# Bank-level handshake between the PE window sums and the DVE accumulation in `edge_stage`

A Trainium2 kernel in raw Bass, reviewed for correctness before it was run.

## The reference

~~~python
import numpy as np
import jax
import jax.numpy as jnp
def _softmax(x, axis=-1):
    return jax.nn.softmax(x, axis=axis)
def _gelu(x):
    return jax.nn.gelu(x, approximate=True)
def _silu(x):
    return jax.nn.silu(x)
def _sigmoid(x):
    return jax.nn.sigmoid(x)
def _layernorm(x, axis=-1, eps=1e-05):
    m = jnp.mean(x, axis=axis, keepdims=True)
    v = jnp.var(x, axis=axis, keepdims=True)
    return (x - m) / jnp.sqrt(v + eps)
def _scatter_add(tgt, idx, src, axis=0):
    return tgt.at[idx].add(src)
def _segment_sum(src, seg, n):
    return jax.ops.segment_sum(src, seg, n)
kernel_name = 'mk_gnn_ffn_d2_gnn_r8_3c0a08'
def setup_inputs(seed: int=0):
    np.random.seed(seed)
    _w = jnp.asarray
    def _rec_inputs():
        import jax
        import jax.numpy as jnp
        _gk = jax.random.key(seed)
        x = -0.0002117 + 1 * jax.random.normal(jax.random.fold_in(_gk, 1), (6250, 256), jnp.float32)
        _s = jax.random.randint(jax.random.fold_in(_gk, 2), (50000,), 0, 6250, jnp.int32)
        _d = jax.random.randint(jax.random.fold_in(_gk, 3), (50000,), 0, 6250, jnp.int32)
        _loop = jnp.arange(6250, dtype=jnp.int32)
        src = jnp.concatenate([_s, _d, _loop])
        dst = jnp.concatenate([_d, _s, _loop])
        _o = jnp.argsort(dst, stable=True)
        src = src[_o]
        dst = dst[_o]
        return (x, src, dst)
    x, src, dst = _rec_inputs()
    def _L0_gnn_setup():
        import jax, jax.numpy as jnp
        import numpy as np
        N = 12500
        E = 200000
        D = 256
        BN_EPS = 1e-05
        key = jax.random.key(seed)
        ks = jax.random.split(key, 6)
        node_feats = jax.random.normal(ks[0], (N, D), dtype=jnp.float32)
        src = jax.random.randint(ks[1], (E,), 0, N, dtype=jnp.int64)
        dst = jax.random.randint(ks[2], (E,), 0, N, dtype=jnp.int64)
        eps = jnp.zeros((1,), dtype=jnp.float32)
        W1 = jax.random.normal(ks[3], (D, 2 * D), dtype=jnp.float32) * (1.0 / np.sqrt(D))
        b1 = jnp.zeros((2 * D,), dtype=jnp.float32)
        W2 = jax.random.normal(ks[4], (2 * D, D), dtype=jnp.float32) * (1.0 / np.sqrt(2 * D))
        b2 = jnp.zeros((D,), dtype=jnp.float32)
        gamma = jnp.ones((D,), dtype=jnp.float32)
        beta = jnp.zeros((D,), dtype=jnp.float32)
        return {'node_feats': node_feats, 'src': src, 'dst': dst, 'eps': eps, 'W1': W1, 'b1': b1, 'W2': W2, 'b2': b2, 'gamma': gamma, 'beta': beta}
    _L0_gnn_all = _L0_gnn_setup()
    _L0_gnn_in = {k: v for k, v in _L0_gnn_all.items() if k in ('eps', 'W1', 'b1', 'W2', 'b2', 'gamma', 'beta')}
    del _L0_gnn_all
    def _L0_ffn_setup():
        import jax, jax.numpy as jnp
        import numpy as np
        N_EXPERTS = 8
        TOP_K = 2
        key = jax.random.key(seed)
        ks = jax.random.split(key, 5)
        B, T, C, E, H = (8, 256, 256, 8, 682)
        scale = 1.0 / np.sqrt(C)
        return {'x': jax.random.normal(ks[0], (B, T, C), dtype=jnp.float32), 'router_w': jax.random.normal(ks[1], (E, C), dtype=jnp.float32) * scale, 'w1': jax.random.normal(ks[2], (E, H, C), dtype=jnp.float32) * scale, 'w2': jax.random.normal(ks[3], (E, C, H), dtype=jnp.float32) * (1.0 / np.sqrt(H)), 'w3': jax.random.normal(ks[4], (E, H, C), dtype=jnp.float32) * scale}
    _L0_ffn_all = _L0_ffn_setup()
    _L0_ffn_in = {k: v for k, v in _L0_ffn_all.items() if k in ('router_w', 'w1', 'w2', 'w3')}
    del _L0_ffn_all
    def _L1_gnn_setup():
        import jax, jax.numpy as jnp
        import numpy as np
        N = 6250
        E = 100000
        DIN = 256
        DOUT = 256
        K = 3
        key = jax.random.key(seed)
        k1, k2, k3 = jax.random.split(key, 3)
        x = jax.random.normal(k1, (N, DIN), dtype=jnp.float32)
        edge_index = jax.random.randint(k2, (2, E), 0, N, dtype=jnp.int32)
        limit = float(np.sqrt(6.0 / (DIN + DOUT)))
        weight = jax.random.uniform(k3, (K + 1, DIN, DOUT), dtype=jnp.float32, minval=-limit, maxval=limit)
        bias = jnp.zeros((DOUT,), dtype=jnp.float32)
        return {'x': x, 'edge_index': edge_index, 'weight': weight, 'bias': bias}
    _L1_gnn_all = _L1_gnn_setup()
    _L1_gnn_in = {k: v for k, v in _L1_gnn_all.items() if k in ('weight', 'bias')}
    del _L1_gnn_all
    def _L1_ffn_setup():
        import math
        import jax, jax.numpy as jnp
        import numpy as np
        CAPACITY_FACTOR = 1.25
        key = jax.random.key(seed)
        ks = jax.random.split(key, 5)
        B, L, D, F, E = (8, 1024, 256, 1024, 8)
        h = jax.random.normal(ks[0], (B, L, D), dtype=jnp.float32)
        gate_w = jax.random.normal(ks[1], (D, E), dtype=jnp.float32) * 0.02
        gate_b = jnp.zeros((E,), dtype=jnp.float32)
        w1 = jax.random.normal(ks[2], (E, D, F), dtype=jnp.float32) * (1.0 / math.sqrt(D))
        b1 = jnp.zeros((E, F), dtype=jnp.float32)
        w2 = jax.random.normal(ks[3], (E, F, D), dtype=jnp.float32) * (1.0 / math.sqrt(F))
        b2 = jnp.zeros((E, D), dtype=jnp.float32)
        return {'h': h, 'gate_w': gate_w, 'gate_b': gate_b, 'w1': w1, 'b1': b1, 'w2': w2, 'b2': b2}
    _L1_ffn_all = _L1_ffn_setup()
    _L1_ffn_in = {k: v for k, v in _L1_ffn_all.items() if k in ('gate_w', 'gate_b', 'w1', 'b1', 'w2', 'b2')}
    del _L1_ffn_all
    return {'x': x, 'src': src, 'dst': dst, 'L0_gnn_eps': _L0_gnn_in['eps'], 'L0_gnn_W1': _L0_gnn_in['W1'], 'L0_gnn_b1': _L0_gnn_in['b1'], 'L0_gnn_W2': _L0_gnn_in['W2'], 'L0_gnn_b2': _L0_gnn_in['b2'], 'L0_gnn_gamma': _L0_gnn_in['gamma'], 'L0_gnn_beta': _L0_gnn_in['beta'], 'L0_ffn_router_w': _L0_ffn_in['router_w'], 'L0_ffn_w1': _L0_ffn_in['w1'], 'L0_ffn_w2': _L0_ffn_in['w2'], 'L0_ffn_w3': _L0_ffn_in['w3'], 'L1_gnn_weight': _L1_gnn_in['weight'], 'L1_gnn_bias': _L1_gnn_in['bias'], 'L1_ffn_gate_w': _L1_ffn_in['gate_w'], 'L1_ffn_gate_b': _L1_ffn_in['gate_b'], 'L1_ffn_w1': _L1_ffn_in['w1'], 'L1_ffn_b1': _L1_ffn_in['b1'], 'L1_ffn_w2': _L1_ffn_in['w2'], 'L1_ffn_b2': _L1_ffn_in['b2']}
def reference(x, src, dst, L0_gnn_eps, L0_gnn_W1, L0_gnn_b1, L0_gnn_W2, L0_gnn_b2, L0_gnn_gamma, L0_gnn_beta, L0_ffn_router_w, L0_ffn_w1, L0_ffn_w2, L0_ffn_w3, L1_gnn_weight, L1_gnn_bias, L1_ffn_gate_w, L1_ffn_gate_b, L1_ffn_w1, L1_ffn_b1, L1_ffn_w2, L1_ffn_b2):
    import jax
    import jax.numpy as jnp
    def _L0_gnn_ref(node_feats, src, dst, eps, W1, b1, W2, b2, gamma, beta):
        import jax, jax.numpy as jnp
        import numpy as np
        N = 12500
        E = 200000
        D = 256
        BN_EPS = 1e-05
        n = node_feats.shape[0]
        neigh = jax.ops.segment_sum(node_feats[src], dst, num_segments=n)
        h = (1.0 + eps) * node_feats + neigh
        h = jax.nn.relu(h @ W1 + b1) @ W2 + b2
        mean = jnp.mean(h, axis=0)
        var = jnp.mean(jnp.square(h - mean), axis=0)
        h = (h - mean) * jax.lax.rsqrt(var + BN_EPS) * gamma + beta
        return h
    def _L0_ffn_ref(x, router_w, w1, w2, w3):
        import jax, jax.numpy as jnp
        import numpy as np
        N_EXPERTS = 8
        TOP_K = 2
        B, T, C = x.shape
        flat = x.reshape(-1, C)
        logits = flat @ router_w.T
        probs = jax.nn.softmax(logits, axis=-1)
        topk_probs, topk_idx = jax.lax.top_k(probs, TOP_K)
        topk_probs = topk_probs / (jnp.sum(topk_probs, axis=-1, keepdims=True) + 1e-09)
        onehot = jax.nn.one_hot(topk_idx, N_EXPERTS, dtype=flat.dtype)
        gates = jnp.einsum('nk,nke->ne', topk_probs, onehot)
        h1 = jnp.einsum('nc,ehc->neh', flat, w1)
        h3 = jnp.einsum('nc,ehc->neh', flat, w3)
        h = jax.nn.silu(h1) * h3
        y = jnp.einsum('neh,ech->nec', h, w2)
        out = jnp.einsum('ne,nec->nc', gates, y)
        return out.reshape(B, T, C)
    def _L1_gnn_ref(x, edge_index, weight, bias):
        import jax, jax.numpy as jnp
        import numpy as np
        N = 6250
        E = 100000
        DIN = 256
        DOUT = 256
        K = 3
        num_nodes = x.shape[0]
        loops = jnp.arange(num_nodes, dtype=edge_index.dtype)
        row = jnp.concatenate([edge_index[0], loops])
        col = jnp.concatenate([edge_index[1], loops])
        deg = jax.ops.segment_sum(jnp.ones_like(row, dtype=x.dtype), row, num_segments=num_nodes)
        deg_inv_sqrt = jnp.where(deg > 0, jax.lax.rsqrt(jnp.maximum(deg, 1e-30)), 0.0)
        Lvals = -deg_inv_sqrt[row] * deg_inv_sqrt[col]
        Lvals = jnp.where(row == col, Lvals + 1.0, Lvals)
        def spmm(v):
            return jax.ops.segment_sum(Lvals[:, None] * v[col], row, num_segments=num_nodes)
        out = jnp.matmul(x, weight[0])
        Tx_0 = x
        Tx_1 = spmm(x)
        out = out + jnp.matmul(Tx_1, weight[1])
        for k in range(2, K + 1):
            Tx_2 = 2.0 * spmm(Tx_1) - Tx_0
            out = out + jnp.matmul(Tx_2, weight[k])
            Tx_0, Tx_1 = (Tx_1, Tx_2)
        return out + bias
    def _L1_ffn_ref(h, gate_w, gate_b, w1, b1, w2, b2):
        import math
        import jax, jax.numpy as jnp
        import numpy as np
        CAPACITY_FACTOR = 1.25
        B, L, D = h.shape
        E = gate_w.shape[1]
        T = B * L
        C = max(1, math.ceil(CAPACITY_FACTOR * T / E))
        x = h.reshape(T, D)
        logits = x @ gate_w + gate_b
        probs = jax.nn.softmax(logits, axis=-1)
        idx = jnp.argmax(probs, axis=-1)
        prb = jnp.take_along_axis(probs, idx[:, None], axis=1)[:, 0]
        one_hot = jax.nn.one_hot(idx, E, dtype=jnp.float32)
        pos = (jnp.cumsum(one_hot, axis=0) * one_hot).sum(-1).astype(jnp.int32) - 1
        kept = pos < C
        pos_safe = jnp.where(kept, pos, C)
        buf = jnp.zeros((E, C, D), dtype=h.dtype).at[idx, pos_safe].set(x, mode='drop')
        hmid = jax.nn.relu(jnp.einsum('ecd,edf->ecf', buf, w1) + b1[:, None, :])
        ybuf = jnp.einsum('ecf,efd->ecd', hmid, w2) + b2[:, None, :]
        pos_g = jnp.minimum(pos, C - 1)
        y_tok = ybuf[idx, pos_g] * (prb * kept)[:, None]
        y = y_tok.reshape(B, L, D)
        y = jnp.nan_to_num(y, nan=0.0, posinf=10000.0, neginf=-10000.0)
        return y
    edge_index = jnp.stack([src, dst])
    x = x + _L0_gnn_ref(_layernorm(x, axis=-1), src, dst, L0_gnn_eps, L0_gnn_W1, L0_gnn_b1, L0_gnn_W2, L0_gnn_b2, L0_gnn_gamma, L0_gnn_beta)
    x = x + _L0_ffn_ref(_layernorm(x, axis=-1)[None], L0_ffn_router_w, L0_ffn_w1, L0_ffn_w2, L0_ffn_w3)[0]
    x = x + _L1_gnn_ref(_layernorm(x, axis=-1), edge_index, L1_gnn_weight, L1_gnn_bias)
    x = x + _L1_ffn_ref(_layernorm(x, axis=-1)[None], L1_ffn_gate_w, L1_ffn_gate_b, L1_ffn_w1, L1_ffn_b1, L1_ffn_w2, L1_ffn_b2)[0]
    return x
_drawn_inputs = setup_inputs
def setup_inputs(seed=0):
    import zlib
    import numpy as np
    out = dict(_drawn_inputs(seed))
    spreads = {'L0_gnn_b1': (0.0, 0.1),
     'L0_gnn_b2': (0.0, 2.0),
     'L0_gnn_gamma': (1.0, 0.2),
     'L0_gnn_beta': (0.0, 0.1),
     'L1_gnn_bias': (0.0, 0.8),
     'L1_ffn_gate_b': (0.0, 0.8),
     'L1_ffn_b1': (0.0, 0.8),
     'L1_ffn_b2': (0.0, 2.0)}
    factors = {'L1_ffn_gate_w': 8.0, 'L1_ffn_w1': 8.0, 'L1_ffn_w2': 8.0}
    for name, (base, spread) in spreads.items():
        noise = np.random.default_rng([zlib.crc32(name.encode()), seed]).standard_normal(out[name].shape)
        drawn = base * np.exp(spread * noise) if base else spread * noise
        out[name] = jnp.asarray(drawn.astype(out[name].dtype))
    for name, factor in factors.items():
        out[name] = (out[name] * factor).astype(out[name].dtype)
    return out
~~~

## The kernel before

This version failed with a data race:

~~~text
PsumBankConflict: PSUM bank conflict (core 0): DVE READ(s0_p_sum) and the earlier PE WRITE(s0_p_sum) both use PSUM bank 0, partitions 0-31, and nothing orders them: the earlier instruction is PE instruction #997 and engine DVE is only synchronized with PE instructions through #995. Two engines may not access one 2048-byte PSUM bank within the same 32-partition quadrant at the same time, reads included and whether or not their bytes overlap (here partitions 0-127 on PE and 0-127 on DVE): the bank is one single-ported RAM per partition and the hardware does not arbitrate. On trn2 the NEFF runs to completion and NRT reports TRAINIUM_NC_ERROR_TYPE_PSUM_COLLISION (NRT_EXEC_COMPLETED_WITH_ERR, code 1004), a colliding read can return corrupted data and a colliding Activation or DVE write is mostly dropped; measured for every pairing of a PE write, an Activation read or write and a DVE read or write in one block, clean across quadrants and across banks. Order the two with a semaphore wait, or put them on different banks. (neuron-cc's scheduler fences such pairs, in a pass concourse does not run; Tile serializes the accesses to each PSUM bank.)
Prior Instruction I-2159 :  PE Matmult out=[dt.float32@s0_p_sum_set+384:[[2048, 128], [1, 128]]] in=[dt.float32@s0_hot_set+128:[[2048, 128], [1, 128]], dt.float32@s0_gath_set+384:[[4096, 128], [1, 128]]] start_tensor_calc=True stop_tensor_calc=True tile_size=(128, 128) tile_position=(0, 0)  update:S[s0_summed]++1
[cut]
~~~

Parts that the change does not touch are left out, as marked.

~~~python
import numpy as np
from contextlib import ExitStack
import concourse.bass as bass
from concourse import mybir
from concourse.alu_op_type import AluOpType as ALU
F32 = mybir.dt.float32
BF16 = mybir.dt.bfloat16
I32 = mybir.dt.int32
U32 = mybir.dt.uint32
ACT = mybir.ActivationFunctionType
AX = mybir.AxisListType
DVE_ENGINE = mybir.EngineType.DVE
PE_ENGINE = mybir.EngineType.PE
P = 128
N = 6250
D = 256
DH = D // P
NB = -(-N // P)
NP = NB * P
LAST = N - (NB - 1) * P
E_IN = 106250
G = 8
ET_IN = -(-E_IN // P)
ET = -(-(ET_IN + NB) // (2 * G)) * 2 * G
EP = ET * P
NG = ET // G
PAD_KEY = NP - 1
ACC_W = NP + P
HID = 512
NE = 8
H0 = 682
F1 = 1024
CAP = -(-125 * N // (100 * NE))
LN_EPS = 1e-5
CH = 512
CHUNKS = [(c, min(CH, NP - c)) for c in range(0, NP, CH)]
class Scope:
# ... lines 38 to 46 left out
    def sb(self, name, shape, dt):
        return self.ctx.enter_context(self.nc.sbuf_tensor(f"{self.tag}_{name}", shape, dt))
    def ps(self, name, shape, dt=F32):
        return self.ctx.enter_context(self.nc.psum_tensor(f"{self.tag}_{name}", shape, dt))
    def sem(self, name):
        self.sems.append(self.nc.alloc_semaphore(name=f"{self.tag}_{name}"))
# ... lines 53 to 84 left out
def ends_stage(nc, K, dst_p, src_p, dst_r, src_r, rows, by_dst, R):
    with Scope(nc, "end") as s:
# ... lines 87 to 100 left out
        loaded, rows_out, rows_ready, paired = (s.sem(n) for n in ("loaded", "rows_out", "rows_ready", "paired"))
        prep, started, col_ready, chain, summed = (s.sem(n) for n in ("prep", "started", "col_ready", "chain", "summed"))
        pieces = [(c, min(512, ET - c)) for c in range(0, ET, 512)]
        with nc.Block() as block:
# ... lines 105 to 124 left out
            def _(pe):
# ... lines 126 to 129 left out
                pe.wait_ge(chain, 6)
                nc.tensor.matmul(p_bad[:, :], K["ones"][:, :], bad[:, :], start=True, stop=True).then_inc(summed, 1)
            @block.vector
            def _(dve):
# ... lines 134 to 152 left out
                nc.vector.tensor_reduce(bad[:, :], high[:, :], AX.X, ALU.max).then_inc(chain, 1)
                dve.wait_ge(summed, 1)
                nc.vector.tensor_scalar(R["unsorted"][:, :], p_bad[:, :], 1.0, None, ALU.min).then_inc(chain, 1)
                dve.wait_ge(chain, 7)
# ... lines 157 to 162 left out
def counts_stage(nc, K, tag, which, key_p, other_p, R, when):
    deg = which == 1
    NH = 2 if deg else 1
    with Scope(nc, tag) as s:
# ... lines 167 to 184 left out
        with nc.Block() as block:
# ... lines 186 to 222 left out
                    nc.vector.tensor_scalar(degc[:, :], total[:, 0, :], 1.0, None, ALU.max).then_inc(cnt_done, 1)
                    dve.wait_ge(pre_done, 1)
                    for b in range(NB):
                        dve.wait_ge(chain, b + 1)
                        nc.vector.tensor_tensor(excl[:, b + 1:b + 2], excl[:, b:b + 1], p_tot[:, b:b + 1],
                                                ALU.add).then_inc(chain, 1)
                    dve.wait_ge(chain, NB + 1)
                    nc.vector.tensor_tensor(K["first"][:, which, :], excl[:, 0:NB], p_pre[:, :],
                                            ALU.add).then_inc(chain, 1)
                    if deg:
                        nc.vector.tensor_copy(K["nloop"][:, :], total[:, 1, :]).then_inc(cnt_done, 1)
                        dve.wait_ge(rooted, 1)
                        nc.vector.reciprocal(K["dis"][:, :], rdeg[:, :]).then_inc(chain, 1)
                        dve.wait_ge(chain, NB + 3)
                        nc.vector.tensor_tensor(rdeg[:, :], K["dis"][:, :], K["dis"][:, :], ALU.mult).then_inc(chain, 1)
                        dve.wait_ge(chain, NB + 4)
                        nc.vector.tensor_tensor(degc[:, :], rdeg[:, :], degc[:, :], ALU.mult).then_inc(chain, 1)
                        dve.wait_ge(chain, NB + 5)
                        nc.vector.tensor_scalar(rdeg[:, :], degc[:, :], -0.5, 1.5, ALU.mult, ALU.add).then_inc(chain, 1)
                        dve.wait_ge(chain, NB + 6)
                        nc.vector.tensor_tensor(K["dis"][:, :], rdeg[:, :], K["dis"][:, :], ALU.mult).then_inc(chain, 1)
                        dve.wait_ge(chain, NB + 7)
                        nc.vector.tensor_scalar(K["ndis"][:, :], K["dis"][:, :], -1.0, None, ALU.mult).then_inc(chain, 1)
                        dve.wait_ge(chain, NB + 8)
                    else:
                        dve.wait_ge(chain, NB + 2)
                when(dve, R, body)
            if deg:
                @block.scalar
                def _(act):
                    act.wait_ge(cnt_done, 2)
                    nc.scalar.activation(rdeg[:, :], degc[:, :], ACT.Sqrt).then_inc(rooted, 1)
            @block.tensor
            def _(pe):
                def count(h, start, stop):
                    for g in range(G):
                        last = nc.tensor.matmul(p_cnt[:, 0:NH, :], oh_lo[:, h, g], oh_hi[:, h, 0:NH, g],
                                                start=start and g == 0, stop=stop and g == G - 1)
                    last.then_inc(counted, 1)
                def body():
                    for h in range(2):
                        pe.wait_ge(hots, h + 1)
                        pe.wait_ge(hots_hi, NH * (h + 1))
                        count(h, h == 0, False)
                    with pe.Fori(1, NG // 2 - 1) as i:
                        for h in range(2):
                            pe.wait_ge(hots, 2 * i + h + 1)
                            pe.wait_ge(hots_hi, 2 * NH * i + NH * (h + 1))
                            count(h, False, False)
                    for h in range(2):
                        pe.wait_ge(hots, NG - 1 + h)
                        pe.wait_ge(hots_hi, NH * (NG - 1 + h))
                        count(h, False, h == 1)
                    pe.wait_ge(cnt_done, 1)
                    nc.tensor.matmul(p_pre[:, :], K["after"][:, :], total[:, 0, :], start=True, stop=True)
                    nc.tensor.matmul(p_tot[:, :], K["ones"][:, :], total[:, 0, :],
                                     start=True, stop=True).then_inc(pre_done, 1)
                when(pe, R, body)
def early(q, k):
    return isinstance(q, int) and q < k
def over_groups(eng, body):
    body(0, 0, 0)
    body(1, 1, 0)
    with eng.Fori(1, NG // 2 - 1) as i:
        for h in range(2):
            body(h, 2 * i + h, i)
    body(0, NG - 2, NG // 2 - 1)
    body(1, NG - 1, NG // 2 - 1)
def edge_stage(nc, K, tag, R, spread=None, sort=None, when=always):
    with Scope(nc, tag) as s:
        pieces = [(c, min(512, ET - c)) for c in range(0, ET, 512)]
        pool_go = s.sem("pool_go")
        if spread:
            placed_in, table, acc = spread
            pairs = s.sb("pairs", [P, ET, 2], I32)
            col = s.sb("col", [P, ET], F32)
            gidx = s.sb("gidx", [P, 2, G], U32)
            gath = s.sb("gath", [P, 2, G, D], F32)
            hot = s.sb("hot", [P, 2, G, P], F32)
            p_sum = s.ps("p_sum", [P, G // 2, 2, 2 * P])
            p_first = p_sum[:, :, :, :].rearrange("p b t x -> p b (t x)")
            pairs_in, prep, starts, col_ready = (s.sem(n) for n in ("pairs_in", "prep", "starts", "col_ready"))
            gidx_ready, hot_ready = s.sem("gidx_ready"), s.sem("hot_ready")
            gathered = [s.sem(f"gathered{h}") for h in range(2)]
            summed, added = s.sem("summed"), s.sem("added")
        if sort:
            which, key_p, other_p, rows, placed_out = sort
            ends = s.sb("ends", [P, 2, ET], I32)
            part_i = s.sb("part_i", [P, ET], I32)
            lo_b = s.sb("lo_b", [P, ET], BF16)
            hi_b = s.sb("hi_b", [P, ET], BF16)
            key_f = s.sb("key_f", [P, ET], F32)
            row = s.sb("row", [P, 2, 2, G * P], F32)
            oh_lo = s.sb("oh_lo", [P, 2, G, P], BF16)
            oh_hi = s.sb("oh_hi", [P, 2, G, NB], BF16)
            oh_loT = s.sb("oh_loT", [P, G, P], F32)
            base = s.sb("base", [P, 2, G + 1, NB], F32)
            same = s.sb("same", [P, 2, P], F32)
            rank = s.sb("rank", [P, G], F32)
            picked = s.sb("picked", [P, G, NB], F32)
            place_f = s.sb("place_f", [P, G], F32)
            place_i = s.sb("place_i", [P, G], I32)
            pl_hi = s.sb("pl_hi", [P, G], I32)
            pl_lo = s.sb("pl_lo", [P, G], I32)
            addr_f = s.sb("addr_f", [P, G], F32)
            addr = s.sb("addr", [P, 2, G], U32)
            pair = s.sb("pair", [P, 2, G, 2], I32)
            p_cnt = s.ps("p_cnt", [P, 2, 512])
            p_pick = s.ps("p_pick", [P, 2, 512])
            loaded, keyed = s.sem("loaded"), s.sem("keyed")
            row_in = [s.sem(f"row_in{h}") for h in range(2)]
            hots, hotsT, counted = s.sem("hots"), s.sem("hotsT"), s.sem("counted")
            based, base_moved, pick_done = s.sem("based"), s.sem("base_moved"), s.sem("pick_done")
            ranked, chain, addr_ready, pair_ready = s.sem("ranked"), s.sem("chain"), s.sem("addr_ready"), s.sem("pair_ready")
            scattered = [s.sem(f"scattered{h}") for h in range(2)]
            PS = 7
        with nc.Block() as block:
            @block.sync
            def _(sp):
                def body():
                    if spread:
                        sp.dma_start(pairs[:, :, :], placed_in.rearrange("(p t) k -> p t k", p=P)).then_inc(pairs_in, 16)
                    if sort:
                        sp.dma_start(ends[:, 0, :], key_p).then_inc(loaded, 16)
                        sp.dma_start(ends[:, 1, :], other_p).then_inc(loaded, 16)
                        def load(h, q, i):
                            if not early(q, 2):
                                sp.wait_ge(ranked, G * (q - 1))
                                sp.wait_ge(hotsT, q - 1)
                            for r in range(2):
                                sp.dma_start(row[:, h, r, :], rows[which, r, bass.ds(q * (G * P), G * P)]
                                             .partition_broadcast(P)).then_inc(row_in[h], 16)
                        over_groups(sp, load)
                when(sp, R, body)
            @block.tensor
            def _(pe):
                def tile_starts():
                    pe.wait_ge(prep, 1)
                    for n, (c, w) in enumerate(pieces):
                        nc.tensor.matmul(p_first[:, n, 0:w], K["ones"][0:1, :], col[0:1, c:c + w],
                                         start=True, stop=True).then_inc(starts, 1)
                    pe.wait_ge(col_ready, len(pieces))
                def counts(h, q, i):
                    pe.wait_ge(hots, 2 * q + 2)
                    if not early(q, 2):
                        pe.wait_ge(based, q - 1)
                    for g in range(G):
                        last = nc.tensor.matmul(
                            p_cnt[:, h, g * NB:G * NB].rearrange("p (g b) -> p g b", b=NB),
                            oh_lo[:, h, g], bc_mid(oh_hi[:, h, g], G - g), start=(g == 0), stop=(g == G - 1))
                    last.then_inc(counted, 1)
                def sums(h, q, i):
                    pe.wait_ge(gathered[h], 16 * G * i + 16 * G)
                    pe.wait_ge(hot_ready, q + 1)
                    for g in range(G):
                        if not early(q, 1):
                            pe.wait_ge(added, q * G + g - G + 1)
                        for d in range(2):
                            last = nc.tensor.matmul(p_sum[:, g // 2, g % 2, d * P:(d + 1) * P],
                                                    gath[:, h, g, d * P:(d + 1) * P], hot[:, h, g],
                                                    start=True, stop=True)
                        last.then_inc(summed, 1)
                def picks(h, q, i):
                    pe.wait_ge(hotsT, q + 1)
                    pe.wait_ge(based, q + 1)
                    if not early(q, 2):
                        pe.wait_ge(chain, PS * (q - 1))
                    for g in range(G):
                        last = nc.tensor.matmul(p_pick[:, h, g * NB:(g + 1) * NB], oh_loT[:, g],
                                                base[:, h, g], start=True, stop=True)
                    last.then_inc(pick_done, 1)
                def group(h, q, i):
                    if sort:
                        counts(h, q, i)
                    if spread:
                        sums(h, q, i)
                    if sort:
                        picks(h, q, i)
                def body():
                    if spread:
                        tile_starts()
                    over_groups(pe, group)
                when(pe, R, body)
            @block.vector
            def _(dve):
                def spread_start():
                    dve.wait_ge(pairs_in, 16)
                    nc.vector.tensor_copy(col[:, :], pairs[:, :, 0]).then_inc(prep, 1)
                    dve.wait_ge(prep, 1)
                    for n, (c, w) in enumerate(pieces):
                        dve.wait_ge(starts, n + 1)
                        nc.vector.tensor_tensor(col[:, c:c + w], col[:, c:c + w], p_first[:, n, 0:w],
                                                ALU.subtract).then_inc(col_ready, 1)
                    dve.wait_ge(col_ready, len(pieces))
                    windows_hot(0, 0)
                def windows_hot(h, q):
                    nc.vector.tensor_tensor(hot[:, h], bc_mid(K["iota"][:, :], G),
                                            bc_last(col[:, bass.ds(q * G, G)], P), ALU.is_equal).then_inc(hot_ready, 1)
                def adds(h, q, i):
                    if not (isinstance(q, int) and q == NG - 1):
                        if not early(q, 1):
                            dve.wait_ge(summed, q * G)
                        windows_hot(1 - h, q + 1)
                    offs = nc.values_load_multi_w_load_instructions(
                        pairs[0:1, bass.ds(q * G, G), 0], engines=[DVE_ENGINE], min_val=0, max_val=PAD_KEY,
                        skip_runtime_bounds_check_because="an edge's end is a node or PAD_KEY")[1]
                    for g in range(G):
                        dve.wait_ge(summed, q * G + g + 1)
                        if not (early(q, 1) and g == 0):
                            dve.wait_ge(added, q * G + g)
                        win = acc[:, :, bass.ds(offs[g], P)]
                        nc.vector.tensor_tensor(win, win, p_sum[:, g // 2, g % 2, :].rearrange("p (d v) -> p d v", d=2),
                                                ALU.add).then_inc(added, 1)
                def sort_start():
                    dve.wait_ge(loaded, 32)
                    nc.vector.tensor_scalar(part_i[:, :], ends[:, 0, :], P - 1, None, ALU.bitwise_and).then_inc(keyed, 1)
                    nc.vector.tensor_copy(key_f[:, :], ends[:, 0, :]).then_inc(keyed, 1)
                    nc.vector.tensor_copy(base[:, 0, 0, :], K["first"][:, which, :]).then_inc(keyed, 1)
                    dve.wait_ge(keyed, 3)
                    nc.vector.tensor_copy(lo_b[:, :], part_i[:, :]).then_inc(keyed, 1)
                    dve.wait_ge(keyed, 4)
                    nc.vector.tensor_scalar(part_i[:, :], ends[:, 0, :], 7, None, ALU.arith_shift_right).then_inc(keyed, 1)
                    dve.wait_ge(keyed, 5)
                    nc.vector.tensor_copy(hi_b[:, :], part_i[:, :]).then_inc(keyed, 1)
                    dve.wait_ge(keyed, 6)
                    key_hots(0, 0)
                def key_hots(h, q):
                    nc.vector.tensor_tensor(oh_lo[:, h], bc_mid(K["iota_b"][:, :], G),
                                            bc_last(lo_b[:, bass.ds(q * G, G)], P), ALU.is_equal).then_inc(hots, 1)
                    nc.vector.tensor_tensor(oh_hi[:, h], bc_mid(K["iota_b"][:, 0:NB], G),
                                            bc_last(hi_b[:, bass.ds(q * G, G)], NB), ALU.is_equal).then_inc(hots, 1)
                def ranks(h, q, i):
                    if not early(q, 1):
                        dve.wait_ge(pick_done, q)
                        dve.wait_ge(chain, PS * q)
                    dve.wait_ge(row_in[h], 32 * i + 32)
                    nc.vector.tensor_scalar(oh_loT[:, :].rearrange("p g e -> p (g e)"), row[:, h, 1, :],
                                            K["part"][:, 0:1], None, ALU.is_equal).then_inc(hotsT, 1)
                    dve.wait_ge(counted, q + 1)
                    if not early(q, 1):
                        dve.wait_ge(base_moved, q)
                    nc.vector.tensor_tensor(base[:, h, 1:G + 1, :], bc_mid(base[:, h, 0, :], G),
                                            p_cnt[:, h, 0:G * NB].rearrange("p (g b) -> p g b", g=G),
                                            ALU.add).then_inc(based, 1)
                    for g in range(G):
                        if not (early(q, 1) and g < 2):
                            dve.wait_ge(ranked, q * G + g - 1)
                        nc.vector.scalar_tensor_tensor(same[:, g % 2, :], row[:, h, 0, g * P:(g + 1) * P],
                                                       key_f[:, bass.ds(q * G + g, 1)],
                                                       K["before"][:, :], ALU.is_equal, ALU.mult,
                                                       accum_out=rank[:, g:g + 1]).then_inc(ranked, 1)
                    dve.wait_ge(based, q + 1)
                    nc.vector.tensor_copy(base[:, 1 - h, 0, :], base[:, h, G, :]).then_inc(base_moved, 1)
                    if not (isinstance(q, int) and q == NG - 1):
                        key_hots(1 - h, q + 1)
                def places(h, q, i):
                    dve.wait_ge(pick_done, q + 1)
                    c = q * PS
                    nc.vector.tensor_tensor(picked[:, :, :], p_pick[:, h, 0:G * NB].rearrange("p (g b) -> p g b", g=G),
                                            oh_hi[:, h], ALU.mult).then_inc(chain, 1)
                    dve.wait_ge(chain, c + 1)
                    nc.vector.tensor_reduce(place_f[:, :], picked[:, :, :], AX.X, ALU.add).then_inc(chain, 1)
                    dve.wait_ge(ranked, q * G + G)
                    dve.wait_ge(chain, c + 2)
                    nc.vector.tensor_tensor(place_i[:, :], place_f[:, :], rank[:, :], ALU.add).then_inc(chain, 1)
                    dve.wait_ge(chain, c + 3)
                    nc.vector.tensor_scalar(pl_hi[:, :], place_i[:, :], 7, None, ALU.arith_shift_right).then_inc(chain, 1)
                    nc.vector.tensor_scalar(pl_lo[:, :], place_i[:, :], P - 1, None, ALU.bitwise_and).then_inc(chain, 1)
                    dve.wait_ge(chain, c + 5)
                    nc.vector.tensor_scalar(addr_f[:, :], pl_lo[:, :], float(ET), None, ALU.mult).then_inc(chain, 1)
                    dve.wait_ge(chain, c + 6)
                    if not early(q, 2):
                        dve.wait_ge(scattered[h], 16 * G * i)
                    nc.vector.tensor_tensor(addr[:, h, :], addr_f[:, :], pl_hi[:, :], ALU.add).then_inc(chain, 1)
                    dve.wait_ge(chain, c + 7)
                    dve.sem_inc(addr_ready, 1)
                def group(h, q, i):
                    if sort:
                        ranks(h, q, i)
                    if spread:
                        adds(h, q, i)
                    if sort:
                        places(h, q, i)
                def body():
                    if spread:
                        spread_start()
                    if sort:
                        sort_start()
                    over_groups(dve, group)
                when(dve, R, body)
            @block.scalar
            def _(act):
                def group(h, q, i):
                    if spread:
                        if not early(q, 2):
                            act.wait_ge(gathered[h], 16 * G * i)
                        nc.scalar.copy(gidx[:, h, :], pairs[:, bass.ds(q * G, G), 1]).then_inc(gidx_ready, 1)
                    if sort:
                        if not early(q, 2):
                            act.wait_ge(scattered[h], 16 * G * i)
                        for k in range(2):
                            nc.scalar.copy(pair[:, h, :, k], ends[:, k, bass.ds(q * G, G)]).then_inc(pair_ready, 1)
                def body():
                    if spread:
                        act.wait_ge(pairs_in, 16)
                    if sort:
                        act.wait_ge(loaded, 32)
                    over_groups(act, group)
                when(act, R, body)
            @block.gpsimd
            def _(pool):
                def gathers(h, q, i):
                    pool.wait_ge(gidx_ready, q + 1)
                    pool.sem_inc(pool_go, 1)
                    if not early(q, 2):
                        pool.wait_ge(summed, (q - 1) * G)
                        pool.sem_inc(pool_go, 1)
                    for g in range(G):
                        nc.gpsimd.indirect_dma_start(
                            out=gath[:, h, g, :], out_offset=None, in_=table,
                            in_offset=bass.IndirectOffsetOnAxis(ap=gidx[:, h, g:g + 1], axis=0)).then_inc(gathered[h], 16)
                def scatters(h, q):
                    pool.wait_ge(pair_ready, 2 * q + 2)
                    pool.sem_inc(pool_go, 1)
                    pool.wait_ge(addr_ready, q + 1)
                    pool.sem_inc(pool_go, 1)
                    for g in range(G):
                        nc.gpsimd.indirect_dma_start(
                            out=placed_out, out_offset=bass.IndirectOffsetOnAxis(ap=addr[:, h, g:g + 1], axis=0),
                            in_=pair[:, h, g, :], in_offset=None).then_inc(scattered[h], 16)
                def group(h, q, i):
                    if spread:
                        gathers(h, q, i)
                    if sort and not early(q, 1):
                        scatters(1 - h, q - 1)
                def body():
                    over_groups(pool, group)
                    if sort:
                        scatters(1, NG - 1)
                        for h in range(2):
                            pool.wait_ge(scattered[h], 16 * G * (NG // 2))
                when(pool, R, body)
def clear_stage(nc, tag, arrays, acc):
    with Scope(nc, tag) as s:
        ROWS = 8
        zero = s.sb("zero", [P, ROWS * D], F32)
        made, stored = s.sem("made"), s.sem("stored")
        n = 0
        with nc.Block() as block:
            @block.vector
            def _(dve):
                nc.vector.memset(zero[:, :], 0.0).then_inc(made, 1)
                nc.vector.memset(acc[:, :, :], 0.0).then_inc(made, 1)
                dve.wait_ge(made, 2)
            @block.sync
            def _(sp):
                sp.wait_ge(made, 1)
                n = 0
                for a in arrays:
                    for r in range(0, a.shape[0], P * ROWS):
                        m = min(ROWS, (a.shape[0] - r) // P)
                        sp.dma_start(a[r:r + m * P, :].rearrange("(p r) d -> p (r d)", p=P),
                                     zero[:, 0:m * D]).then_inc(stored, 16)
                        n += 1
                sp.wait_ge(stored, 16 * n)
def norm_stage(nc, K, tag, X, x_in=None, xl_out=None, scaled_out=None, turned=None, proj=None):
    W = proj[0].shape[1] if proj else 0
    with Scope(nc, tag) as s:
# ... lines 591 to 609 left out
        PAIRS = NB // 2
# ... lines 611 to 758 left out
def network0_stage(nc, K, tag, X, acc, w1_in, b1_in, w2_in, b2_in, gamma_in, beta_in):
    MH = HID // P
    with Scope(nc, tag) as s:
# ... lines 762 to 768 left out
        NC = len(CHUNKS)
# ... lines 770 to 782 left out
        CW = CHUNKS[-1][1]
# ... lines 784 to 918 left out
def laplace_stage(nc, K, tag, X, acc, out, order, w_in, prev, prev2, mine, table, bias_in):
    last_term = order == 3
    with Scope(nc, tag) as s:
# ... lines 922 to 934 left out
        t_in = [s.sem(f"t_in{h}") for h in range(2)]
        cut, cleared, summed, parted = s.sem("cut"), s.sem("cleared"), s.sem("summed"), s.sem("parted")
        lapl, termed, turned, evac = s.sem("lapl"), s.sem("termed"), s.sem("turned"), s.sem("evac")
        scaled, outd, added, biased = s.sem("scaled"), s.sem("outd"), s.sem("added"), s.sem("biased")
        mine_stored = [s.sem(f"mine_stored{h}") for h in range(2)]
        xs_stored = [s.sem(f"xs_stored{h}") for h in range(2)]
        LOADS = 1 if order == 1 else 2
        with nc.Block() as block:
# ... lines 943 to 954 left out
            def _(act):
                def cut_block(h, b, first):
                    if not first:
                        act.wait_ge(summed, b - 1)
                    nc.scalar.copy(fm[:, h], acc[:, :, bass.ds(b * P, P)]).then_inc(cut, 1)
                def step(h, b, i, first):
# ... lines 961 to 979 left out
            def _(pe):
                pe.wait_ge(loaded, 32)
                def step(h, b, i, first):
# ... lines 983 to 985 left out
                    for k in range(DH):
                        last = nc.tensor.transpose(p_sum[:, h, k * P:(k + 1) * P], fm[:, h, k], K["ident"][:, :])
                    last.then_inc(summed, 1)
                    pe.wait_ge(termed, b + 1)
                    if not first:
# ... lines 991 to 996 left out
                    if not first:
                        pe.wait_ge(added, b - 1)
                    for k in range(DH):
                        last = nc.tensor.matmul(p_out[:, h, 0:D], tT[:, h, k], w[:, k, :],
# ... lines 1001 to 1004 left out
            def _(dve):
                if last_term:
                    dve.wait_ge(loaded, 32)
                def step(h, b, i, first):
                    dve.wait_ge(cut, b + 1)
                    nc.vector.tensor_copy(acc[:, :, bass.ds(b * P, P)], K["zero"][:, :, :]).then_inc(cleared, 1)
                    dve.wait_ge(summed, b + 1)
                    nc.vector.tensor_scalar(part[:, h, :], p_sum[:, h, 0:D], K["ndis"][:, bass.ds(b, 1)], None,
                                            ALU.mult).then_inc(parted, 1)
# ... lines 1014 to 1030 left out
                    ob = out[:, bass.ds(b, 1), :].rearrange("p a d -> p (a d)")
                    nc.vector.tensor_tensor(ob, ob, p_out[:, h, 0:D], ALU.add).then_inc(added, 1)
                    if last_term:
                        xb = X[:, bass.ds(b, 1), :].rearrange("p a d -> p (a d)")
                        dve.wait_ge(added, b + 1)
                        nc.vector.tensor_tensor(xb, xb, bias[:, :], ALU.add).then_inc(biased, 1)
                        dve.wait_ge(biased, 2 * b + 1)
# ... lines 1038 to 1201 left out
def combine_stage(nc, K, tag, X, R, top, rows, out=None):
    with Scope(nc, tag) as s:
# ... lines 1204 to 1211 left out
        with nc.Block() as block:
# ... lines 1213 to 1234 left out
            def _(dve):
# ... lines 1236 to 1239 left out
                STEPS = 8 if out is not None else 2
# ... lines 1241 to 1279 left out
def experts0_stage(nc, K, tag, R, w13_in, w2_in, rows, out_rows):
    HW = H0 // 2
    KH = -(-H0 // P)
    KL = H0 - (KH - 1) * P
    with Scope(nc, tag) as s:
# ... lines 1285 to 1303 left out
        with nc.Block() as block:
# ... lines 1305 to 1317 left out
            def _(pe):
                def x_turn(h, t, i, first):
                    pe.wait_ge(x_in[h], 16 * i + 16)
                    if not (first and h == 0):
                        pe.wait_ge(xT_ready, t)
                    for k in range(DH):
# ... lines 1324 to 1407 left out
            def _(dve):
                def step(h, t, i, first):
                    first_of_all = first and h == 0
                    for c in range(2):
                        dve.wait_ge(silud, 2 * t + c + 1)
# ... lines 1413 to 1435 left out
def experts1_stage(nc, K, tag, w1_in, b1_in, w2_in, b2_in, rows, out_rows):
    MF = F1 // P
    TT = T1E // P
    TC = CH // P
    NCH = T1E // CH
    with Scope(nc, tag) as s:
# ... lines 1442 to 1456 left out
        XP = NCH * DH
        HP = NCH * MF
        LOADS = 5
# ... lines 1460 to 1465 left out
        with nc.Block() as block:
# ... lines 1467 to 1484 left out
            def _(pe):
                def expert(h, e, i, first):
                    pe.wait_ge(e_in[h], 16 * LOADS * i + 16 * LOADS)
                    for c in range(NCH):
                        for k in range(DH):
                            j = c * DH + k
                            if not (first and j < 2):
                                pe.wait_ge(xT_ready, e * XP + j - 1)
                            for t in range(TC):
# ... lines 1494 to 1496 left out
                    for c in range(NCH):
                        pe.wait_ge(xT_ready, e * XP + (c + 1) * DH)
                        for m in range(MF):
                            j = c * MF + m
                            if not (first and j < 4):
                                pe.wait_ge(h_ready, e * HP + j - 3)
                            for k in range(DH):
# ... lines 1504 to 1507 left out
                        for t in range(TC):
                            j = c * TC + t
                            if not (first and j < 2):
                                pe.wait_ge(y_ready, e * TT + j - 1)
                            for m in range(MF):
# ... lines 1513 to 1519 left out
            def _(act):
                def expert(h, e, i, first):
                    act.wait_ge(e_in[h], 16 * LOADS * i + 16 * LOADS)
                    for c in range(NCH):
                        for m in range(MF):
                            act.wait_ge(h_mm, e * HP + c * MF + m + 1)
                            if not (first and c == 0):
                                act.wait_ge(y_mm, e * TT + c * TC)
                            nc.scalar.activation(hid[:, m, :], p_h[:, m % 4, :], ACT.Relu,
# ... lines 1529 to 1531 left out
            def _(dve):
                def expert(h, e, i, first):
# ... lines 1534 to 1541 left out
                    for j in range(TT):
                        dve.wait_ge(y_mm, e * TT + j + 1)
                        if not (first and j < 2):
                            dve.wait_ge(y_stored[j % 2], 16 * (e * (TT // 2) + j // 2))
                        nc.vector.tensor_tensor(y[:, j % 2, :], p_y[:, j % 2, 0:D], b2[:, h, :],
# ... lines 1547 to 1557 left out
def make_constants(nc, ctx):
    K = {}
    for name, shape, dt in (("ones", [P, P], F32), ("iota", [P, P], F32), ("iota_b", [P, P], BF16),
# ... lines 1561 to 1563 left out
        K[name] = ctx.enter_context(nc.sbuf_tensor(f"k_{name}", shape, dt))
    return K
def kernel_body(nc, x, dst_p, src_p, dst_r, src_r, eps, m_w1, m_b1, m_w2, m_b2, gamma, beta,
                        router, w13, w2e, cheb_w, cheb_b, gate_w, gate_b, f_w1, f_b1, f_w2, f_b2, out):
    def dram(name, shape, dt=F32):
        return nc.dram_tensor(name, shape, dt, kind="Internal").ap()
# ... lines 1570 to 1577 left out
    with ExitStack() as ctx:
        def sb(name, shape, dt=F32):
            return ctx.enter_context(nc.sbuf_tensor(name, shape, dt))
        K = make_constants(nc, ctx)
        X = sb("X", [P, NB, D])
        R = {"gate": sb("r_gate", [P, 2, NB]), "to": sb("r_to", [P, 2, NB], I32),
# ... lines 1584 to 1587 left out
        with nc.sbuf_tensor("acc_a", [P, DH, ACC_W], F32) as acc:
# ... lines 1589 to 1601 left out
        with nc.sbuf_tensor("acc_b", [P, DH, ACC_W], F32) as acc, nc.sbuf_tensor("cheb", [P, NB, D], F32) as cheb:
# ... lines 1603 to 1613 left out
def kernel(**inputs):
# ... lines 1615 to 1638 left out
    args = [nc.dram_tensor(f"in_{k}", v.shape, mybir.dt.from_np(v.dtype), kind="ExternalInput").ap()
            for k, v in arrays.items()]
    args.append(nc.dram_tensor("out_x", (N, D), F32, kind="ExternalOutput").ap())
# ... lines 1642 to 1645 left out
~~~

## The change

`p_sum` packs two tiles' window sums into each 2 KiB PSUM bank, four banks for the eight tiles of a group. The change moves the PE/DVE handshake from single tiles to bank pairs. DVE starts on a bank only when both tiles in it have been summed, and PE refills a bank only when both of its previous tiles have been added into `acc`. The even tile of each pair carries the wait and the odd tile relies on program order.

~~~diff
--- before.py
+++ after.py
@@ -374,10 +374,10 @@
                 def sums(h, q, i):
                     pe.wait_ge(gathered[h], 16 * G * i + 16 * G)
                     pe.wait_ge(hot_ready, q + 1)
                     for g in range(G):
-                        if not early(q, 1):
-                            pe.wait_ge(added, q * G + g - G + 1)
+                        if g % 2 == 0 and not early(q, 1):
+                            pe.wait_ge(added, q * G + g - G + 2)
                         for d in range(2):
                             last = nc.tensor.matmul(p_sum[:, g // 2, g % 2, d * P:(d + 1) * P],
                                                     gath[:, h, g, d * P:(d + 1) * P], hot[:, h, g],
                                                     start=True, stop=True)
@@ -426,9 +426,10 @@
                     offs = nc.values_load_multi_w_load_instructions(
                         pairs[0:1, bass.ds(q * G, G), 0], engines=[DVE_ENGINE], min_val=0, max_val=PAD_KEY,
                         skip_runtime_bounds_check_because="an edge's end is a node or PAD_KEY")[1]
                     for g in range(G):
-                        dve.wait_ge(summed, q * G + g + 1)
+                        if g % 2 == 0:
+                            dve.wait_ge(summed, q * G + g + 2)
                         if not (early(q, 1) and g == 0):
                             dve.wait_ge(added, q * G + g)
                         win = acc[:, :, bass.ds(offs[g], P)]
                         nc.vector.tensor_tensor(win, win, p_sum[:, g // 2, g % 2, :].rearrange("p (d v) -> p d v", d=2),
~~~

## The check

The check is the build for the chip, then a run in the instruction-level simulator with its race detector on. The run must end, and the outputs must be finite and agree with the reference within bounds. The ways it can end:

A. it passes
B. a data race: two accesses to the same memory (SBUF, PSUM or DRAM) that nothing orders, a PSUM bank conflict among them
C. a semaphore race: a wait that different increments can meet, or an increment or clear that is not ordered with a wait and can change what the wait sees
D. deadlock or hang: instructions wait on each other for ever, whether the build finds the cycle, the simulator stops, or the run times out
E. NaN or inf turns up in an output or on the way
F. wrong values: finite, but they differ from the reference by more than the check allows
G. a read of memory that was never written or still holds another tile's data, or an access out of bounds
H. the build refuses the kernel: no space, an operand or instruction that the hardware rules do not allow, or a check of the builder such as low-precision accumulation
I. the chip stops the program with an error

## The review, before the run

**`p_sum`, the place changed.** The shape `[P, G // 2, 2, 2 * P]` in float32 gives 2 × 256 × 4 = 2048 bytes per `g // 2`, so tiles g and g+1 (g even) share one bank. The PSUM page of the Trainium skill forbids two engines on one bank and quadrant at once, even when the bytes differ. The handshake must therefore cover the pair.

- **PE write, then DVE read.** Each tile issues two matmuls and increments `summed` once on the second. After group q's tile g+1 the count is 8q+g+2. DVE waits at even g for `q * G + g + 2`, so both tiles of the bank are complete. Its odd read follows in program order. At g=6 the wait is 8q+8, exactly the group's total.
- **DVE read, then PE write.** PE waits at even g for `added` ≥ 8q+g−6. Group q−1's tile g+1 brings `added` to 8(q−1)+g+2 = 8q+g−6, so both old reads are done. The odd tile's matmuls follow that wait on the same queue.
- **First group.** No wait at q=0. The earlier users of these banks are the `p_first` reads, closed by `pe.wait_ge(col_ready, len(pieces))`: ET is 880, so two pieces and a count of 2. At q=1 the waits are 2, 4, 6, 8, all reached by group 0.
- **Loop and tail.** The loop runs q = 2 to 107, then 108 and 109 with NG = 110. `early` is false for an expression, so the waits are emitted there.

**Deadlock.** `sums(q)` needs adds of group q−1 only, and `adds(q)` needs sums of group q only. `hot_ready` reaches q+1 inside `adds(q-1)`, before its tile loop. `places(q-1)` needs `picks(q-1)`, which PE issues after `sums(q-1)`. Pool issues `gathers(q)` before `scatters(q-1)`, so `sums(q)` does not depend on the scatter. No cycle found.

**Other reuse in the stage.**
- `hot[1-h]` is rewritten after `summed` ≥ 8q, so `sums(q-1)` has finished reading it.
- `gath[h]` is refilled after `summed` ≥ 8(q−1), so `sums(q-2)` is done.
- `gidx` waits for its half's earlier gathers; `pair` and `addr` wait for their half's earlier scatters. The thresholds 128·i match eight DMAs of 16.
- `p_cnt[h]` and `p_pick[h]` each own a bank. `based` ≥ q−1 and `chain` ≥ 7(q−1) cover the reads of group q−2.
- `oh_loT` waits on `pick_done`. `base` row 0 is ordered through `base_moved`.
- Overlapping `acc` windows are serialised by `dve.wait_ge(added, q * G + g)`.

**Semaphores.** Only PE increments `summed` and only DVE increments `added`. The totals stay at 880 each. The edit adds no increment, only changes thresholds and drops waits that program order replaces.

**PSUM bits and values.** Every sum is a single `start=True, stop=True` matmul. A later start in the bank clears written-bits but not the neighbour's data, and nothing accumulates. The arithmetic and its order are unchanged.

**Space and indices.** The stage uses 4 + 2 + 2 = 8 banks, as before. The last window starts at 6271 and ends at 6399, inside `ACC_W` = 6400.

**Least trust.** The handshake itself is closed. The earlier run stopped at the second tile of `s0` (offset 384 is g=1, d=1), so that run proved nothing about later groups or the following stages. In a spread-only stage the final `added` increment has no explicit wait inside the block. It relies on the block's end, whose code is not shown. The omitted norm, Laplace and expert stages, with routing sensitive to small numeric differences, also cannot be checked here.

Chances: A 73, B 9, C 2, D 4, E 1, F 6, G 2, H 1, I 2.

Forecast: A

## The result

The version passed the check.

## Why

The failed run of the version before decides what was wrong. The tool named a PE write at `s0_p_sum_set+384`, with inputs at `s0_hot_set+128` and `s0_gath_set+384`. In `p_sum[:, g // 2, g % 2, d * P:(d + 1) * P]` that is g = 1, d = 1, in the first bank. The DVE was "only synchronized with PE instructions through #995", two matmuls before the reported #997. Those two are tile 1's pair, so the DVE had waited for tile 0 alone. Its read of tile 0 was unordered against the write of tile 1.

The layout `[P, G // 2, 2, 2 * P]` makes that fatal. Two tiles of 256 float32 values fill one 2048-byte bank.

**PE write before DVE read.** At even g the DVE now waits with `dve.wait_ge(summed, q * G + g + 2)`. Each tile adds one to `summed`, so tiles g and g+1 are both complete. The odd tile's read follows on the same queue. Keeping `g + 1` here would restore the reported conflict.

**DVE read before PE write.** At even g the PE waits with `pe.wait_ge(added, q * G + g - G + 2)`. For q = 1, g = 0 that is 2, so both of group 0's reads of that bank are finished. The old threshold was 1, which left the read of tile 1 open while the PE refilled tile 0. No run shown reached a report of this direction. Mending only the DVE side would have left it exposed (not run).

**No threshold out of reach.** ET is 880 and NG is 110. In the last group (q = 109) at g = 6 the DVE waits for 872 + 8 = 880, the total of `summed`. A slip to `g + 3` would ask for 881 and hang there (not run). On the PE side the same place asks for 872 + 6 − 6 = 872, which group 108 supplies.

**No cycle.** Between `summed` and `added`, sums of a group wait on adds of no group later than the one before, and adds wait on sums of no group later than their own. The next `hot` half is made before the tile loop in `adds`, so the stricter waits do not withhold it.

**The first users of the banks.** `tile_starts` writes `p_first`, a view of `p_sum`. It ends with `pe.wait_ge(col_ready, len(pieces))`, so the DVE has finished both reads before group 0, which has no `added` wait.

**Values.** Each matmul in `sums` has `start=True, stop=True`. A start clears written-bits over the bank but not its data, so tile g+1 leaves tile g's result intact. Nothing accumulates in `p_sum`, and additions into `acc` stay serialised by `dve.wait_ge(added, q * G + g)`.

The pass shows that the simulator found no remaining unordered pair and that outputs stayed within bounds. It does not isolate the two edits, since no run shown has only one of them. Nor does it show how the omitted end of `Scope` and `Block` orders the last adds before the next stage, only that no race was reported.

## On a chip

The bank handshake should carry over, because both counters are incremented by the matmul and the add themselves, and the PSUM page says that such increments fire at completion. Open on a chip are timing and numerics: the ScalarE page says that functions such as `exp` and `sqrt` are table approximations with error budgets, and the reference's top-k and argmax could flip near a tie. Nothing shown says how closely the simulator follows those tables.

## The review in hindsight

The forecast was right. The deciding step was to work out that two tiles share one 2048-byte bank and then to check both directions with numbers: "After group q's tile g+1 the count is 8q+g+2" for the read, and "8(q−1)+g+2 = 8q+g−6" for the refill. Testing the refill direction mattered, because the earlier report showed only the other one.

One step was too short. "Pool issues `gathers(q)` before `scatters(q-1)`, so `sums(q)` does not depend on the scatter" is true of `scatters(q-1)` but does not cover the scatters before it. In a stage that both spreads and sorts, `gathers(q)` stands behind `scatters(q-2)` on the Pool queue, and that waits on `addr_ready` from `places(q-2)`. The PE issues `picks(q-2)`, which feeds `places(q-2)`, before `sums(q-1)`, so there is still no cycle. The conclusion stands, but the link should have been followed.

## What to carry to other kernels

When several tiles share one PSUM bank in the same 32-partition quadrants, the semaphores must order every pair of accesses by different engines to that bank, not just those to the same tile. Check both directions: here, all writes of the bank before its first read, and all reads before the next write. After raising a threshold, compare the last group's wait with the total number of increments, and check that the producer can reach it without the waiter's progress past that wait. When a race report names one direction of a reuse, work out the opposite direction before running again.
